# A change to a kernel

A Trainium2 kernel in raw Bass. Each change is traced through the code before it is run; then its result is given, and at the end why.

## The inputs

From the reference program:

~~~python
kernel_name = 'mk_vit_tower_d1_tok_img512_r4_b00faf'
~~~

The reference program's inputs, by name, type and shape:

~~~text
x: float32 [128, 2, 104, 104]
L0_tok_gamma: float32 [10, 104, 104]
L0_tok_beta: float32 [10, 104, 104]
L0_tok_W: float32 [128, 10, 8, 8]
L0_tok_b: float32 [128]
L0_attn_Wq: float32 [128, 128]
L0_attn_bq: float32 [128]
L0_attn_Wv: float32 [128, 128]
L0_attn_bv: float32 [128]
L0_attn_hyperplanes: float32 [17, 5]
L0_ffn_ln1_g: float32 [128]
L0_ffn_ln1_b: float32 [128]
L0_ffn_Wq: float32 [128, 128]
L0_ffn_bq: float32 [128]
L0_ffn_Wk: float32 [128, 128]
L0_ffn_bk: float32 [128]
L0_ffn_Wv: float32 [128, 128]
L0_ffn_bv: float32 [128]
L0_ffn_Wo: float32 [128, 128]
L0_ffn_bo: float32 [128]
L0_ffn_gate_W: float32 [128, 8]
L0_ffn_gate_b: float32 [8]
L0_ffn_W1: float32 [8, 128, 512]
L0_ffn_b1: float32 [8, 512]
L0_ffn_W2: float32 [8, 512, 128]
L0_ffn_b2: float32 [8, 128]
~~~

## The kernel

This version passes the check below. Parts that the changes do not touch are left out, as marked.

~~~python
from contextlib import ExitStack
import concourse.bass as bass
import numpy as np
from concourse import mybir
F32 = mybir.dt.float32
BF16 = mybir.dt.bfloat16
I32 = mybir.dt.int32
U32 = mybir.dt.uint32
ALU = mybir.AluOpType
ACT = mybir.ActivationFunctionType
AX = mybir.AxisListType
IMG, CH, SIDE, HP, PATCH = 128, 2, 104, 4, 8
GRID = SIDE // PATCH
T = GRID * GRID
# ... lines 15 to 34 left out
def after(eng, sem, value):
    if isinstance(value, int) and value <= 0:
        return
    eng.wait_ge(sem, value)
# ... lines 39 to 56 left out
def hold(pool, passed):
    pool.sem_inc(passed, 1)
# ... lines 59 to 61 left out
    def sem(self, name):
        if name not in self.sems:
            self.sems[name] = self.kept.enter_context(self.nc.semaphore(f"{self.stage}_{name}"))
        return self.sems[name]
# ... lines 66 to 104 left out
        self.which = [n.sb(f"which{p}", [1, SLOTS]) for p in range(2)]
        self.first_row = [n.sb(f"first_row{p}", [1, SLOTS]) for p in range(2)]
        self.tile_expert, self.tile_row = (n.sb(x, [1, SLOTS], I32) for x in ("tile_expert", "tile_row"))
def patch_tokens(nc, kept, ready, hT, ident, ximg, xblk, xpatch, gam, bet, wtok, btok):
# ... lines 109 to 120 left out
    with ExitStack() as ctx:
        n = Names(nc, ctx, "tok", kept)
        sem = n.sem
# ... lines 124 to 164 left out
        def scale(eng, ops, g, made):
# ... lines 166 to 169 left out
            for s, (x, j) in enumerate(((pat[i % NPT], j0), (low, j0), (low, j0 + 1), (top, j0), (top, j0 + 1))):
# ... lines 171 to 173 left out
                by = gam_sb[:, s, t0:t0 + m].rearrange("p (j o) -> p j o", o=1).broadcast_to([128, m, IMG])
                ops.tensor_tensor(out, x[:, j:j + m, :], by, ALU.mult).then_inc(sem(made), 1)
        with nc.Block() as block:
            @block.sync
            def _(sp):
                def load(i):
                    last = (i - 2) * NQ
                    after(sp, sem("by_pool"), scaled(last, True))
                    hold(sp, sem("pass"))
                    after(sp, sem("by_dve"), scaled(last, False))
                    hold(sp, sem("pass"))
# ... lines 185 to 195 left out
                for i in range(2, GRID):
                    load(i)
                    if i == GRID // 2:
                        for dst, src in ready.loads:
                            sp.dma_start(dst, src).then_inc(ready.loaded, 16)
# ... lines 201 to 287 left out
            def _(dve):
# ... lines 289 to 348 left out
                def evac(g):
                    i, j0, m = where(g)
                    dve.wait_ge(sem("done"), g + 1)
                    by = rb[:, :].rearrange("p (b o) -> p b o", o=1).broadcast_to([128, IMG, m])
# ... lines 353 to 362 left out
    def __init__(self, i, number, it=None):
        self.i, self.number, self.it = i, number, it
# ... lines 365 to 372 left out
    def has(self, d):
        return self.it is not None or 0 <= self.number + d < PAIRS
    def first(self, d):
        return self.it is None and self.number + d == 0
def steps(eng, lead, lag, loop0, step):
    count = (PAIRS - lead - loop0) // Step.UNROLL
    for i in range(-lead, loop0):
        step(Step(i, i))
    for i in range(loop0, loop0 + count * Step.UNROLL):
        step(Step(i, i, 0))
    for i in range(loop0 + count * Step.UNROLL, PAIRS + lag):
        step(Step(i, i))
def until(eng, sem, value, total):
    if isinstance(value, int):
        value = min(value, total)
    after(eng, sem, value)
def lsh_attention(nc, kept, fixed, ready, done_with, hT, ident, drams):
    scale = 1.0 / float(np.sqrt(E))
    den_dram, rec_dram, max_dram, std_dram = drams
    VC = 13
    with ExitStack() as ctx:
        n = Names(nc, ctx, "lsh", kept)
        sem = n.sem
        wq, sel, wv, hyp = fixed.wq, fixed.sel, fixed.wv, fixed.hyp
        col, mean_w, rest_one = fixed.col, fixed.mean_w, fixed.rest_one
        below = n.sb("below", [128, 1])
        cent = [n.sb(f"cent{p}", [128, N2]) for p in range(3)]
        sqr = n.sb("sqr", [128, N2])
        vrow = n.sb("vrow", [1, N2])
        vc, vneg, rstd, nwt, half3 = (n.sb(x, [N2 // VC, VC]) for x in ("vc", "vneg", "rstd", "nwt", "half3"))
        eps = n.sb("eps", [128, 1])
        nbits = n.sb("nbits", [N2 // VC, VC], I32)
        rsb = [n.sb(f"rsb{p}", [128, N2]) for p in range(2)]
        xh = [n.sb(f"xh{p}", [128, 2, TP]) for p in range(3)]
        qp = [n.sb(f"qp{p}", [128, 2, 2, TP]) for p in range(3)]
        bits = [n.sb(f"bits{p}", [128, 2, 2, TP], BF16) for p in range(2)]
        fac = n.sb("fac", [128, 4, 3 * T], BF16)
        scr = [[n.sb(f"scr{p}{im}", [128, 4, 3 * T]) for im in range(2)] for p in range(2)]
        nm = [n.sb(f"nm{im}", [128, 3, 32]) for im in range(2)]
        nmT = [n.sb(f"nmT{im}", [64, T]) for im in range(2)]
        nmb = [n.sb(f"nmb{im}", [128, 3, 4, T]) for im in range(2)]
        vm = [n.sb(f"vm{p}", [128, 2, H, 32]) for p in range(2)]
        vr = [n.sb(f"vr{p}", [128, 2, 2, 4, 32]) for p in range(2)]
        osb = [n.sb(f"osb{p}", [128, 2, N2]) for p in range(2)]
        den, rec = n.sb("den", [104, 26]), n.sb("rec", [104, 26])
        rbc = [n.sb(f"rbc{p}", [128, N2]) for p in range(2)]
        att = [n.sb(f"att{p}", [128, N2]) for p in range(2)]
        g0, g1, g2 = (n.ps(x, [128, 512]) for x in ("g0", "g1", "g2"))
        ps_s = n.ps("s", [128, 4, 512])
        ps_o = n.ps("o", [128, 512])
        LEAD, LAG, LOOP0 = 6, 3, 6
        def two(ap):
            return ap.rearrange("p (i t) -> p i t", t=T)
        def h_of(p):
            return hT[:, bass.ds(p * N2, N2)]
        with nc.Block() as block:
            @block.gpsimd
            def _(pool):
                for s in done_with:
                    pool.sem_clear(s)
            @block.vector
            def _(dve):
                for b in vr:
                    nc.vector.memset(b[:], 0.0).then_inc(sem("cleared"), 1)
                for b in xh:
                    nc.vector.memset(b[:, :, T:TP], 0.0)
                for b in (*qp, *bits):
                    nc.vector.memset(b[:].rearrange("p g i t -> p (g i) t")[:, :, T:TP], 0.0)
                for b in nm:
                    nc.vector.memset(b[:, :, 4:32], 0.0)
                for b in vm:
                    nc.vector.memset(b[:].rearrange("p i h d -> p (i h) d")[:, :, D + 1:32], 0.0)
                nc.vector.memset(half3[:], 1.5)
                nc.vector.memset(eps[:], EPS_LN)
                dve.wait_ge(sem("cleared"), len(vr))
                dve.wait_ge(fixed.loaded, 16 * len(fixed.loads))
                nc.vector.tensor_scalar(below[:], col[:, 2:3], -1.0, None, ALU.mult)
                for b in vm:
                    nc.vector.memset(b[:, :, :, D:D + 1], 1.0)
                for b in vr:
                    for im in range(2):
                        nc.vector.tensor_copy(b[:, im, :, :, D], rest_one[:])
# ... lines 455 to 480 stand in the diff
                    if s.has(-1):
                        p = s.mod(-1, 2)
                        sp.wait_ge(sem("osb"), 2 * i)
                        hold(sp, sem("pass"))
                        after(sp, sem("den"), 16 * (i - 2))
                        sp.dma_start(den_dram[p].rearrange("(j c) -> j c", j=4),
                                     osb[p][D:128:32].rearrange("j g t -> j (g t)")).then_inc(sem("den_st"), 16)
                        sp.wait_ge(sem("den_st"), 16 * i)
                        hold(sp, sem("pass"))
                        after(sp, sem("rec"), i - 1)
                        sp.dma_start(den[:], den_dram[p].rearrange("(r c) -> r c", c=26)).then_inc(sem("den"), 16)
                    if s.has(1):
                        store_max(s, 0)
                    if s.has(4):
                        p = s.mod(4, 2)
                        sp.wait_ge(sem("rs"), (i + 5) * NEWTON_OPS)
                        hold(sp, sem("pass"))
                        after(sp, sem(f"rsb{p}"), 16 * s.half(4))
                        sp.dma_start(std_dram[p, 0:N2].rearrange("(r c) -> r c", c=VC), rstd[:]).then_inc(sem("std_st"), 16)
                    if s.has(5):
                        sp.wait_ge(sem("vrow"), i + 6)
                        hold(sp, sem("pass"))
                        after(sp, sem("seed"), 3 * (i + 5))
                        sp.dma_start(vc[:], vrow[:]).then_inc(sem("vc"), 16)
                    if s.has(-1):
                        p = s.mod(-1, 2)
                        sp.wait_ge(sem("rec"), i)
# ... lines 508 to 515 stand in the diff
                        hold(sp, sem("pass"))
                        after(sp, sem("xh"), i + 3)
                        sp.dma_start(rsb[p][:], std_dram[p, 0:N2].rearrange("(o c) -> o c", o=1).broadcast_to(
                            [128, N2])).then_inc(sem(f"rsb{p}"), 16)
                    if s.has(-1):
                        p = s.mod(-1, 2)
                        sp.wait_ge(sem("rec_st"), 16 * i)
                        hold(sp, sem("pass"))
                        after(sp, sem("att"), i - 2)
                        for g in range(2):
                            sp.dma_start(rbc[p][64 * g:64 * g + 64, :], rec_dram[p].rearrange(
                                "(j g o t) -> g j o t", j=4, g=2, o=1)[g].broadcast_to([4, D, N2])).then_inc(
                                    sem(f"rbc{p}"), 16)
                    if s.has(1):
                        store_max(s, 1)
                steps(sp, LEAD, LAG, LOOP0, step)
            @block.tensor
            def _(pe):
                mm = nc.tensor.matmul
                def strips(x, w, sem_name):
                    for g in range(2):
                        for j in range(4):
                            at = slice(32 * j, 32 * j + 32)
                            mm(ps_s[:, j, g * T:(g + 1) * T], x[at, g, w, 0:128], x[at, g, w, 0:T], start=True, stop=True)
                    for g in range(2):
                        for j in range(4):
                            at = slice(32 * j, 32 * j + 32)
                            last = mm(ps_s[64 * g:64 * g + 64, j, 2 * T:3 * T], x[at, g, w, 128:TP], x[at, g, w, 0:T],
                                      start=True, stop=True)
                    last.then_inc(sem(sem_name), 1)
                def scores(s, im):
                    pe.wait_ge(sem("fe"), 2 * s.i + (3 + im))
                    strips(qp[s.mod(1, 3)], im, "s")
                def buckets(s, d, im):
                    p = s.i + d
                    pe.wait_ge(sem("bits"), 2 * p + 2)
                    after(pe, sem("stt"), 2 * p + im)
                    strips(bits[s.mod(d, 2)], im, "f")
                def weighted(s, d, im):
                    c, par = s.i + d, s.mod(d, 2)
                    pe.wait_ge(sem("exp"), 4 * c + (2 * im + 2))
                    pe.wait_ge(sem("ve"), c + 1)
                    after(pe, sem("osb"), 2 * c + im)
                    until(pe, sem("nmT"), 2 * s.i + (2 if im else 3), 2 * PAIRS)
                    p = scr[par][im]
                    for g in range(2):
                        for j in range(4):
                            mm(ps_o[32 * j:32 * j + 32, g * T:(g + 1) * T], vm[par][:, im, 4 * g + j, :],
                               p[:, j, g * T:(g + 1) * T], start=True, stop=False)
                        for j in range(4):
                            last = mm(ps_o[32 * j:32 * j + 32, g * T:(g + 1) * T], vr[par][:, im, g, j, :],
                                      p[:, j, 2 * T:3 * T], start=False, stop=True)
                    last.then_inc(sem("pv"), 1)
                def maxima(s, im):
                    p = s.i + 1
                    pe.wait_ge(sem("max"), 2 * p + (im + 1))
                    after(pe, sem("nmT"), 2 * p + im)
                    after(pe, sem("osb"), 2 * s.i + im)
                    for x in range(2):
                        mm(ps_o[32 * x:32 * x + 32, N2:N2 + 128], nm[im][:, x, :], ident[:], start=True, stop=True)
                    for x in range(2):
                        last = mm(ps_o[32 * x:32 * x + 32, N2 + 128:N2 + T], nm[im][:, 2, :],
                                  ident[:, 64 * x:64 * x + REM], start=True, stop=True)
                    last.then_inc(sem("mT"), 1)
                def project(s):
                    p, x = s.i + 3, xh[s.mod(3, 3)][:, :, 0:T]
                    pe.wait_ge(sem("xh"), p + 1)
                    until(pe, sem("bits"), 2 * p - 1, 2 * PAIRS)
                    mm(g0[:, 0:N2], wq[:, 0, :], x, start=True, stop=True).then_inc(sem("q"), 1)
                    until(pe, sem("bits"), 2 * p, 2 * PAIRS)
                    until(pe, sem("att"), s.i - 1, PAIRS)
                    mm(g1[:, 0:N2], wq[:, 1, :], x, start=True, stop=True).then_inc(sem("q"), 1)
                def mean(s):
                    after(pe, sem("vrow"), s.i + 6)
                    until(pe, sem("ve"), s.i + 2, PAIRS)
                    mm(g2[:, 0:N2], mean_w[:], h_of(s.i + 6), start=True, stop=True).then_inc(sem("mean"), 1)
                def values(s):
                    until(pe, sem("cent"), s.i + 6, PAIRS)
                    until(pe, sem("vrow"), s.i + 5, PAIRS)
                    pe.wait_ge(sem("xh"), s.i + 2)
                    x = xh[s.mod(1, 3)]
                    for im in range(2):
                        mm(g2[:, im * E:(im + 1) * E], x[:, im, 0:128], wv[:], start=True, stop=True)
                    for im in range(2):
                        for g in range(2):
                            last = mm(g2[64 * g:64 * g + 64, 2 * E + 64 * im:2 * E + 64 * im + 64], x[:, im, 128:TP],
                                      wv[:, 64 * g:64 * g + 64], start=True, stop=True)
                    last.then_inc(sem("v"), 1)
                def planes(s):
                    p, q = s.i + 2, qp[s.mod(2, 3)]
                    pe.wait_ge(sem("qe"), 2 * p + 2)
                    mm(g0[:, 0:N2], hyp[:], q[:, 0, :, 0:T], start=True, stop=True).then_inc(sem("hyp"), 1)
                    mm(g1[:, 0:N2], hyp[:], q[:, 1, :, 0:T], start=True, stop=True).then_inc(sem("hyp"), 1)
                def variance(s):
                    pe.wait_ge(sem("sq"), s.i + 6)
                    pe.wait_ge(sem("cent"), s.i + 6)
                    until(pe, sem("ve"), s.i + 2, PAIRS)
                    mm(g2[:, 0:N2], mean_w[:], sqr[:], start=True, stop=True).then_inc(sem("var"), 1)
                def numerators(s):
                    p, o = s.i - 2, osb[s.mod(-2, 2)]
                    pe.wait_ge(sem("osb"), 2 * p + 2)
                    until(pe, sem("bits"), 2 * s.i + 6, 2 * PAIRS)
                    until(pe, sem("att"), p, PAIRS)
                    for g in range(2):
                        last = mm(g1[:, 0:N2], sel[:, g, :], o[:, g, :], start=g == 0, stop=g == 1)
                    last.then_inc(sem("num"), 1)
                def step(s):
                    if s.has(1):
                        scores(s, 0)
                    if s.has(-1):
                        weighted(s, -1, 1)
                    if s.has(1):
                        values(s)
                    if s.has(2):
                        planes(s)
                    if s.has(1):
                        buckets(s, 1, 1)
                    if s.has(5):
                        variance(s)
                    if s.has(1):
                        maxima(s, 0)
                    if s.has(-2):
                        numerators(s)
                    if s.has(1):
                        scores(s, 1)
                    if s.has(0):
                        weighted(s, 0, 0)
                    if s.has(6):
                        mean(s)
                    if s.has(2):
                        buckets(s, 2, 0)
                    if s.has(3):
                        project(s)
                    if s.has(1):
                        maxima(s, 1)
                steps(pe, LEAD, LAG, LOOP0, step)
            @block.scalar
            def _(act):
                fn = nc.scalar.activation
                def exponentials(s, d, im, x):
                    i, p = s.i + d, scr[s.mod(d, 2)][im]
# ... lines 657 to 667 stand in the diff
                                                [64, 4 * T])).then_inc(sem(f"nmb{im}"), 16)
                def with_bias(s):
                    p, q = s.i + 3, qp[s.mod(3, 3)]
                    after(act, sem("s"), 2 * s.i + 2)
                    for g in range(2):
                        act.wait_ge(sem("q"), 2 * p + (g + 1))
                        fn(q[:, g, :, 0:T], two((g0, g1)[g][:, 0:N2]), ACT.Identity,
                           bias=col[:, g:g + 1]).then_inc(sem("qe"), 1)
                def same(s, d, im):
                    p = s.i + d
                    act.wait_ge(sem("f"), 2 * p + (im + 1))
                    after(act, sem("stt"), 2 * p + im)
                    fn(fac[:], ps_s[:, :, 0:3 * T], ACT.Relu, bias=col[:, 3:4], scale=2.0).then_inc(sem("fe"), 1)
                def square(s):
                    act.wait_ge(sem("cent"), s.i + 6)
                    after(act, sem("var"), s.i + 5)
                    fn(sqr[:], cent[s.mod(5, 3)][:], ACT.Square).then_inc(sem("sq"), 1)
                def v_row(s):
                    act.wait_ge(sem("var"), s.i + 6)
                    after(act, sem("vc"), 16 * (s.i + 5))
                    fn(vrow[:], g2[0:1, 0:N2], ACT.Identity, bias=eps[0:1, :]).then_inc(sem("vrow"), 1)
                def outputs(s, d, im):
                    c, o = s.i + d, osb[s.mod(d, 2)]
                    act.wait_ge(sem("pv"), 2 * c + (im + 1))
                    if im == 0:
                        after(act, sem("num"), c - 1)
                        after(act, sem("den_st"), 16 * (c - 1))
                    fn(o[:, :, im * T:(im + 1) * T], two(ps_o[:, 0:N2]), ACT.Copy).then_inc(sem("osb"), 1)
                def v_copy(s):
                    p, par = s.i + 1, s.mod(1, 2)
                    act.wait_ge(sem("v"), p + 1)
                    after(act, sem("pv"), 2 * p - 2)
                    fn(vm[par][:, :, :, 0:D], g2[:, 0:2 * E].rearrange("p (i h d) -> p i h d", i=2, d=D), ACT.Copy)
                    for g in range(2):
                        at = slice(64 * g, 64 * g + 64)
                        last = fn(vr[par][at, :, g, :, 0:D], g2[at, 2 * E:3 * E].rearrange(
                            "p (i h d) -> p i h d", i=2, d=D), ACT.Copy)
                    last.then_inc(sem("ve"), 1)
                def step(s):
# ... lines 707 to 713 stand in the diff
                    if s.has(1):
                        v_copy(s)
                    if s.has(0):
                        exponentials(s, 0, 0, 1)
                    if s.has(1):
                        same(s, 1, 1)
# ... lines 720 to 726 stand in the diff
                    if s.has(2):
                        same(s, 2, 0)
                    if s.has(0):
                        exponentials(s, 0, 1, 1)
                    if s.has(3):
                        with_bias(s)
                steps(act, LEAD, LAG, LOOP0, step)
            @block.vector
            def _(dve):
                def products(s, im):
                    p = s.i + 1
                    dve.wait_ge(sem("s"), 2 * p + (im + 1))
                    dve.wait_ge(sem("fe"), 2 * p + (im + 1))
                    after(dve, sem("pv"), 2 * p + (im - 3))
                    nc.vector.scalar_tensor_tensor(
                        scr[s.mod(1, 2)][im][:], fac[:], 30.0, ps_s[:, :, 0:3 * T], ALU.add, ALU.mult).then_inc(sem("stt"), 1)
                def row_max(s, im):
                    p = s.i + 1
                    dve.wait_ge(sem("stt"), 2 * p + (im + 1))
                    after(dve, sem("mT"), 2 * p + (im - 1))
                    nc.vector.tensor_reduce(
                        nm[im][:, :, 0:4].rearrange("p x j -> p j x"),
                        scr[s.mod(1, 2)][im][:, :, :].rearrange("p j (x t) -> p j x t", t=T), AX.X, ALU.max,
                        negate=True).then_inc(sem("max"), 1)
# ... lines 751 to 757 stand in the diff
                    after(dve, sem("sq"), s.i + 4)
                    after(dve, sem("xh"), s.i + 4)
                    nc.vector.tensor_tensor(cent[s.mod(6, 3)][:], h_of(s.i + 6), g2[:, 0:N2],
                                            ALU.subtract).then_inc(sem("cent"), 1)
                def signs(s):
                    p, b = s.i + 2, bits[s.mod(2, 2)]
                    after(dve, sem("f"), 2 * s.i + 2)
                    for g in range(2):
                        dve.wait_ge(sem("hyp"), 2 * p + (g + 1))
                        nc.vector.tensor_scalar(b[:, g, :, 0:T], two((g0, g1)[g][:, 0:N2]), below[:], 0.5,
                                                ALU.is_ge, ALU.subtract).then_inc(sem("bits"), 1)
                def normal(s):
                    p = s.mod(3, 2)
                    dve.wait_ge(sem(f"rsb{p}"), 16 * (s.half(3) + 1))
                    dve.wait_ge(sem("cent"), s.i + 4)
                    after(dve, sem("v"), s.i + 1)
                    nc.vector.tensor_tensor(xh[s.mod(3, 3)][:, :, 0:T], two(cent[s.mod(3, 3)][:]), two(rsb[p][:]),
                                            ALU.mult).then_inc(sem("xh"), 1)
                def guess(s):
                    nth = s.i + 5
                    dve.wait_ge(sem("vc"), 16 * (nth + 1))
                    after(dve, sem("rs"), nth * NEWTON_OPS)
                    after(dve, sem("std_st"), 16 * nth)
                    nc.vector.tensor_scalar(nbits[:], vc[:].bitcast(I32), 1, None,
                                            ALU.arith_shift_right).then_inc(sem("seed"), 1)
                    nc.vector.tensor_scalar(vneg[:], vc[:], -0.5, None, ALU.mult).then_inc(sem("seed"), 1)
                    dve.wait_ge(sem("seed"), 3 * nth + 1)
                    nc.vector.tensor_scalar(rstd[:].bitcast(I32), nbits[:], -1.0, RSQRT_MAGIC, ALU.mult,
                                            ALU.add).then_inc(sem("seed"), 1)
                def divide(s):
                    c, p = s.i - 2, s.mod(-2, 2)
                    dve.wait_ge(sem("num"), c + 1)
                    dve.wait_ge(sem(f"rbc{p}"), 32 * (s.half(-2) + 1))
                    after(dve, sem("hnew"), c - 1)
                    nc.vector.tensor_tensor(att[p][:], rbc[p][:], g1[:, 0:N2], ALU.mult).then_inc(sem("att"), 1)
                def reciprocals(s):
                    dve.wait_ge(sem("den"), 16 * s.i)
                    after(dve, sem("rec_st"), 16 * (s.i - 1))
                    nc.vector.reciprocal(rec[:], den[:]).then_inc(sem("rec"), 1)
                def step(s):
                    if s.has(1):
                        products(s, 0)
                        row_max(s, 0)
                    if s.has(2):
                        signs(s)
                    if s.has(1):
                        max_rows(s, 0)
                    if s.has(3):
                        normal(s)
                    if s.has(-2):
                        divide(s)
                    if s.has(-1):
                        reciprocals(s)
                    if s.has(1):
                        products(s, 1)
                        row_max(s, 1)
                    if s.has(6):
                        center(s)
                    if s.has(1):
                        max_rows(s, 1)
                    if s.has(5):
                        guess(s)
                steps(dve, LEAD, LAG, LOOP0, step)
            @block.gpsimd
            def _(pool):
                def less_max(s, im, x):
                    i, p = s.i, scr[s.mod(0, 2)][im]
                    pool.wait_ge(sem(f"nmb{im}"), 48 * (i + 1))
                    for j in (2 * x, 2 * x + 1):
                        v = p[:, j, :].rearrange("p (x t) -> p x t", t=T)
                        nc.gpsimd.tensor_tensor(v, v, nmb[im][:, :, j, :], ALU.add).then_inc(sem("sub"), 1)
                def newton(s):
                    nth = s.i + 4
                    pool.wait_ge(sem("seed"), 3 * nth + 3)
                    k = 0
                    for _ in range(3):
                        for dst, x, z, op in ((nwt, rstd, rstd, ALU.mult), (nwt, nwt, vneg, ALU.mult),
                                              (nwt, nwt, half3, ALU.add), (rstd, rstd, nwt, ALU.mult)):
                            nc.gpsimd.tensor_tensor(dst[:], x[:], z[:], op).then_inc(sem("rs"), 1)
                            k += 1
# ... lines 838 to 854 left out
def ffn_attention(nc, kept, fixed, plan, hT, ident, drams, sorted_dram, run, weights):
# ... lines 856 to 866 left out
    with ExitStack() as ctx:
        n = Names(nc, ctx, "att", kept)
        sem = n.sem
# ... lines 870 to 971 left out
        with nc.Block() as block:
            @block.sync
            def _(sp):
                def step(s):
# ... lines 976 to 985 left out
                    if s.has(-2):
                        p = s.mod(-2, 2)
                        sp.wait_ge(sem("rec_st"), 16 * (i - 1))
                        sp.dma_start(rb[p][:, :, :].rearrange("p g t -> p (g t)"),
                                     rec_dram[p].rearrange("(j o c) -> j o c", j=4, o=1).broadcast_to(
                                         [4, 32, 2 * N2])).then_inc(sem(f"rb{p}"), 16)
                    if s.has(4):
                        sp.wait_ge(sem("vrow"), i + 5)
                        hold(sp, sem("pass"))
                        after(sp, sem("vread"), i + 4)
                        sp.dma_start(vc[0:RV, 0:VC], vrow[:]).then_inc(sem("vc"), 16)
                    if s.has(-1):
                        p = s.mod(-1, 2)
                        sp.wait_ge(sem("den_st"), 16 * i)
                        hold(sp, sem("pass"))
                        after(sp, sem("rec"), i - 1)
                        sp.dma_start(den[:], den_dram[p].rearrange("(r c) -> r c", c=26)).then_inc(sem("den"), 16)
                    if s.has(3):
                        p = s.mod(3, 2)
                        sp.wait_ge(sem("rs"), (i + 4) * NEWTON_OPS)
                        hold(sp, sem("pass"))
# ... lines 1007 to 1010 left out
                        hold(sp, sem("pass"))
                        until(sp, sem("xh"), i + 2, PAIRS)
                        sp.dma_start(rsb[p][:], std_dram[p, 0:N2].rearrange("(o c) -> o c", o=1).broadcast_to(
                            [128, N2])).then_inc(sem(f"rsb{p}"), 16)
                    if i == 2 * PAIRS // 3:
                        sp.wait_ge(sem("h1"), PAIRS // 2)
                        for dst, src in weights:
                            sp.dma_start(dst, src).then_inc(sem("weights"), 16)
# ... lines 1019 to 1283 left out
            def _(dve):
# ... lines 1285 to 1325 left out
                def per_token(x):
                    return x.rearrange("p (c o) -> p c o", o=1).broadcast_to([128, 3, NE])
                def per_expert(x):
                    return x.rearrange("p (o e) -> p o e", o=1).broadcast_to([128, 3, NE])
# ... lines 1330 to 1388 left out
                def scaled_late(s):
# ... lines 1390 to 1392 left out
                    tt_(rows[p][:, :, 0:E], yl[p][:, 0:YW].rearrange("p (c e) -> p c e", c=3)[:, :, 0:E],
                        rstd[:, VC:NV].rearrange("p (c o) -> p c o", o=1).broadcast_to([128, 3, E]),
# ... lines 1395 to 1463 left out
            def _(pool):
# ... lines 1465 to 1474 left out
                def scaled(s):
# ... lines 1476 to 1478 left out
                    nc.gpsimd.tensor_tensor(rows[p][:, :, 0:E],
                                            yl[s.mod(-5, 3)][:, 0:YW].rearrange("p (c e) -> p c e", c=3)[:, :, 0:E],
                                            rstd[:, VC:NV].rearrange("p (c o) -> p c o", o=1).broadcast_to([128, 3, E]),
# ... lines 1482 to 1484 left out
                def scatter(s):
# ... lines 1486 to 1490 left out
                    hold(pool, sem("pass"))
# ... lines 1492 to 1513 left out
                hold(pool, sem("pass"))
# ... lines 1515 to 1529 left out
def experts(nc, kept, plan, col, ident, sorted_dram, out, w1_dram, weights):
# ... lines 1531 to 1533 left out
    with ExitStack() as ctx:
        n = Names(nc, ctx, "moe", kept)
        sem = n.sem
# ... lines 1537 to 1546 left out
        def has(s):
            return not isinstance(s, int) or 0 <= s < SLOTS
        with nc.Block() as block:
            @block.sync
            def _(sp):
                def load(s, k):
# ... lines 1553 to 1556 left out
                    hold(sp, sem("pass"))
# ... lines 1558 to 1566 left out
            def _(pool):
                def step(s, c, turn):
                    pool.wait_ge(sem("ys"), s + 1)
                    hold(pool, sem("pass"))
# ... lines 1571 to 1641 left out
            def _(dve):
                loaded = {}
                def hidden(s, p, c):
# ... lines 1645 to 1647 left out
                    nc.vector.tensor_tensor(pre[p][:], ps_h[p][:, :].rearrange("p (f t) -> p f t", f=FC),
                                            b1_sb[:, bass.ds(e * FC, FC)].rearrange("p (f o) -> p f o", o=1).broadcast_to(
# ... lines 1650 to 1669 left out
def tower(nc, a, out):
    den_dram = nc.dram_tensor("denominators", [2, 8 * N2], F32).ap()
    rec_dram = nc.dram_tensor("reciprocals", [2, 8 * N2], F32).ap()
    max_dram = nc.dram_tensor("maxima", [2, 2, 32, T], F32).ap()
    std_dram = nc.dram_tensor("deviations", [2, 2 * N2], F32).ap()
    sorted_dram = nc.dram_tensor("t_sorted", [SORTED_ROWS, ROW], F32).ap()
    with ExitStack() as ctx:
# ... lines 1677 to 1689 left out
        with ExitStack() as short:
# ... lines 1691 to 1693 left out
            lsh_attention(nc, ctx, first, second, used, hT, ident, (den_dram, rec_dram, max_dram, std_dram))
# ... lines 1695 to 1716 left out
def layout(v):
# ... lines 1718 to 1745 left out
    return {
# ... lines 1747 to 1757 left out
        "gate_w": v["L0_ffn_gate_W"], "gate_b": np.broadcast_to(v["L0_ffn_gate_b"], (128, NE)),
# ... lines 1759 to 1761 left out
        "b2": np.broadcast_to(v["L0_ffn_b2"].reshape(1, -1), (128, NE * E)),
# ... lines 1763 to 1775 left out
~~~

## The check

Each version is built for the chip and then run in the instruction-level simulator with its race detector on. The run must end, and the outputs must be finite and agree with the reference within bounds. A version can fail by a data race, a semaphore race, a deadlock, NaN or inf, wrong values, a read of memory that it has not written, or a refusal by the build. The simulator fills memory that was never written with NaN and refuses most reads of bytes that still belong to an earlier tile. The race detector takes semaphore waits and drains, with what follows from them, as order. Queue order serves between TensorE's matmuls and transposes, except in the row-tile case below; on another engine it does not order a compute instruction's write after an earlier compute instruction's read, whatever the distance. It also counts as data races, when nothing orders them, two engines on one PSUM bank and 32-partition quadrant, reads included; two matmuls from different row tiles of one tiling mode into one bank and quadrant; and two Pool instructions in which different Q7 cores both read or both write the same 16 partitions, the cores being counted from each operand's start partition. A wait on an engine's compute instruction covers its earlier compute instructions. Most reads of SBUF or PSUM bytes last written under another tensor's name are refused, padding included.

## Change 1, to the kernel above

~~~diff
--- before.py
+++ after.py
@@ -455,26 +455,14 @@
         with nc.Block() as block:
             @block.sync
             def _(sp):
-                def keys_max(s, d, im):
-                    p = s.i + d
-                    after(sp, sem("sub"), 8 * p + (4 * im - 4))
-                    hold(sp, sem("pass"))
-                    sp.wait_ge(sem("m_st"), 16 * (2 * p + (im + 1)))
-                    src = max_dram[im]
-                    sp.dma_start(nmb[im][:, 0:2, :, :].rearrange("p g j t -> p (g j t)"),
-                                 src[:, 0:4, :].rearrange("g j t -> g (j t)").rearrange(
-                                     "(o g) c -> o g c", o=1).broadcast_to([128, 2, 4 * T])).then_inc(
-                                         sem(f"nmb{im}"), 16)
                 def store_max(s, im):
                     p = s.i + 1
                     sp.wait_ge(sem("nmT"), 2 * p + (im + 1))
                     hold(sp, sem("pass"))
                     after(sp, sem(f"nmb{im}"), 48 * p)
-                    sp.dma_start(max_dram[im].rearrange("g j t -> (g j) t"), nmT[im][:]).then_inc(sem("m_st"), 16)
+                    sp.dma_start(max_dram[im].rearrange("g j t -> (g j) t"), nmT[im][:]).then_inc(sem(f"m_st{im}"), 16)
                 def step(s):
                     i = s.i
-                    if s.has(0):
-                        keys_max(s, 0, 1)
                     if 0 <= i - PAIRS // 2 < len(ready.loads):
                         dst, src = ready.loads[i - PAIRS // 2]
                         sp.dma_start(dst, src).then_inc(ready.loaded, 16)
@@ -508,8 +496,6 @@
                         hold(sp, sem("pass"))
                         after(sp, sem("att"), i - 2)
                         sp.dma_start(rec_dram[p].rearrange("(r c) -> r c", c=26), rec[:]).then_inc(sem("rec_st"), 16)
-                    if s.has(1):
-                        keys_max(s, 1, 0)
                     if s.has(4):
                         p = s.mod(4, 2)
                         sp.wait_ge(sem("std_st"), 16 * (i + 5))
@@ -657,11 +643,15 @@
                     act.wait_ge(sem("sub"), 8 * i + (4 * im + 2 * x + 2))
                     fn(p[:, 2 * x:2 * x + 2, :], p[:, 2 * x:2 * x + 2, :], ACT.Exp,
                        scale=scale).then_inc(sem("exp"), 1)
-                def rest_max(s, d, im):
+                def keys_max(s, d, im):
                     p = s.i + d
                     after(act, sem("sub"), 8 * p + (4 * im - 4))
                     hold(act, sem("pass"))
-                    act.wait_ge(sem("m_st"), 16 * (2 * p + (im + 1)))
+                    act.wait_ge(sem(f"m_st{im}"), 16 * (p + 1))
+                    nc.scalar.dma_start(nmb[im][:, 0:2, :, :].rearrange("p g j t -> p (g j t)"),
+                                        max_dram[im][:, 0:4, :].rearrange("g j t -> g (j t)").rearrange(
+                                            "(o g) c -> o g c", o=1).broadcast_to([128, 2, 4 * T])).then_inc(
+                                                sem(f"nmb{im}"), 16)
                     for g in range(2):
                         nc.scalar.dma_start(nmb[im][64 * g:64 * g + 64, 2, :, :].rearrange("p j t -> p (j t)"),
                                             max_dram[im][g, 0:4, :].rearrange("(o j) t -> o (j t)", o=1).broadcast_to(
@@ -707,7 +697,7 @@
                     if s.has(5):
                         square(s)
                     if s.has(0):
-                        rest_max(s, 0, 1)
+                        keys_max(s, 0, 1)
                         exponentials(s, 0, 0, 0)
                     if s.has(-1):
                         outputs(s, -1, 1)
@@ -720,7 +710,7 @@
                     if s.has(5):
                         v_row(s)
                     if s.has(1):
-                        rest_max(s, 1, 0)
+                        keys_max(s, 1, 0)
                     if s.has(0):
                         exponentials(s, 0, 1, 0)
                         outputs(s, 0, 0)
@@ -751,7 +741,7 @@
                 def max_rows(s, im):
                     p = s.i + 1
                     dve.wait_ge(sem("mT"), 2 * p + (im + 1))
-                    after(dve, sem("m_st"), 16 * (2 * p + (im - 1)))
+                    after(dve, sem(f"m_st{im}"), 16 * p)
                     nc.vector.tensor_copy(nmT[im][:], ps_o[0:64, N2:N2 + T]).then_inc(sem("nmT"), 1)
                 def center(s):
                     dve.wait_ge(sem("mean"), s.i + 7)
~~~

### Trace

1. Hunks in order.
 - sync: `keys_max` is deleted (DMA of `max_dram[im]` to `nmb[im][:, 0:2]`, waits on `sub` and `m_st`). `store_max` now increments `m_st{im}`. The call `keys_max(s, 0, 1)` is gone.
 - sync: the call `keys_max(s, 1, 0)` is gone.
 - scalar: `rest_max` becomes `keys_max`. It waits on `m_st{im}` for 16(p+1) and issues the 0:2 DMA before its two DMAs of block 2.
 - scalar: both call sites are renamed in place.
 - vector: `max_rows` waits on `m_st{im}` for 16p.
 - Touched: `nmT`, `nmb`, `max_dram`, `m_st0`, `m_st1`, `nmb0`, `nmb1`. No PSUM or SBUF allocation changes.

2. Count of `nmb{im}`. Per pair there is one DMA of 16 into `nmb[im][:, 0:2]` and two of 16 into block 2, for g = 0 and 1: 48. Pool's `pool.wait_ge(sem(f"nmb{im}"), 48 * (i + 1))` and the store's 48p both assume 48, and both are whole-pair totals. Could the three DMAs in flight on one semaphore satisfy a wait too early? Only the full 48 satisfies either wait, so all 3x16 increments must have landed. Pair p+1's increments cannot fill in for pair p's: its issue waits for Pool's subtractions of pair p, which follow Pool's own wait.

3. Count of `m_st{im}`. `store_max(s, im)` runs once per im per step with p = i+1, starting at i = -1 (p = 0). After pair p, `m_st{im}` is 16(p+1).
 - First pair: `keys_max(s, 1, 0)` at i = -1 has p = 0 and waits `m_st0` >= 16. `keys_max(s, 0, 1)` at i = 0 has p = 0 and waits `m_st1` >= 16.
 - Middle, p = 10: both wait for 176, which is eleven stores of that im.
 - Last, p = PAIRS-1: the wait is 16·PAIRS, exactly the total stored. No wait exceeds its supply.

4. Does `nmT[im]` get overwritten while its store reads it? In `max_rows`, pair p waits for `m_st{im}` >= 16p, which is stores 0..p-1 complete. At p = 0 `after` skips the wait and there is no earlier reader. The old values 16(2p-1) for im 0 and 16(2p) for im 1 demanded the same store, number p-1 of that im. That hazard is covered.

5. Could `max_dram[im]` be overwritten before the readers finish? Store p waits for `nmb{im}` >= 48p, so all three reads of pair p-1 have landed, including the one moved to scalar. Write after write: those reads were issued only after `act.wait_ge(sem(f"m_st{im}"), 16 * (p + 1))` for p-1, so store p-1 had landed too. The moved read has the same wait before it, which orders it after its own store.

6. Could `nmb[im][:, 0:2]` be overwritten while Pool reads it? Before pair p's DMAs, `after(act, sem("sub"), 8 * p + (4 * im - 4))` stands. Each `less_max` gives 2 increments, and im 0 with x = 0,1 then im 1 with x = 0,1 gives 8 a pair. For im 0, pair p-1 is finished at 8p-4; for im 1 at 8p. For p = 1 these are 4 and 8, the values waited for. Pool's step order is in lines left out, but the deleted sync block used the same thresholds for the same blocks, and `exponentials` waits on 8i + 4im + 2x + 2, which spells out that order. The three DMAs write disjoint areas: 0:2 on all partitions, block 2 on partitions 0:64, block 2 on 64:128.

7. Semaphore races. Could `m_st{im}` rise past a pending wait by an unordered increment? Store p+1 waits for `nmb{im}` >= 48(p+1), which needs scalar's DMAs for p, issued after scalar's wait at 16(p+1). It also waits for `nmT` 2(p+1)+im+1, which DVE reaches only after its own wait at 16(p+1). Thus each increment follows every wait on the previous value. On `nmb{im}`, pair p's increments follow `m_st{im}` at 16(p+1), hence store p's issue, hence that queue's wait at 48p; Pool's wait at 48p is behind the `sub` wait. `pass` receives increments from both engines, as before, and no printed line waits on it.

8. Order lost with the deleted sync waits. Sync no longer waits itself for `sub` 8i and 8i+4, nor for `m_st`. Remaining sync DMAs, one by one:
 - den store: `osb` 2i for its source and `den` 16(i-2) for den_dram[p]'s previous read.
 - `den[:]` load: `den_st` 16i and `rec` i-1.
 - reciprocals store: `rec` i and `att` i-2; DVE's `divide` waited for both `rbc` loads, which read the same rec_dram slot.
 - `rbc` load: `rec_st` 16i and `att` i-2.
 - deviations store: `rs` (i+5)·NEWTON_OPS and `rsb{p}` for the slot's previous reader.
 - `rsb` load: `std_st` 16(i+5) and `xh` i+3, which covers pair i+2, the last user of that slot.
 - `vc` load: `vrow` i+6 and `seed` 3(i+5).
 - `ready.loads`: written into the second set. No printed line in this stage reads them, and the allocation is left out.
 None of the printed buffers relied on `sub` or `m_st`.

9. Order lost to scalar or DVE. Old scalar waits counted stores of both im. The new one counts only one, but store (p, im) carries `nmT` >= 2p+im+1 through sync's wait, so DVE's progress is still inherited. For `ps_o`, shared by PE, ACT and DVE, the order runs over `mT`, `nmT`, `osb` and `pv`: `maxima` waits on `osb` 2i+im, and `weighted` waits on `nmT` 2i+3 or 2i+2. Those lines are untouched, so no bank conflict appears.

10. Deadlock? Scalar at step i start needs `m_st1` 16(i+1), from sync's end of step i-1, and `sub` 8i, from Pool's pair i-1. Sync at step i end needs `nmb1` 48(i+1), from scalar's start of step i. Sync's `store_max(s, 0)` in step i needs `nmb0` 48(i+1), from scalar's `keys_max(s, 1, 0)` in step i-1, which needs `m_st0` 16(i+1) from sync's step i-1. Each dependency goes to earlier work. Scalar's waits stand where `rest_max` had equal demands, and sync has only lost waits. Start: at i = -1 `store_max` 0 has no `nmb` wait, so the chain begins.

11. Legality. `nc.scalar.dma_start` is a plain fp32 HWDGE copy without cast or accumulate. The Trainium skill's page on DMA bandwidth and descriptors assigns plain copies to SP and ACT. The destination is [128, 2·4·T], with partition as dim 0, and the source broadcasts over 128: the old expression with `src` written out. Bytes `max_dram[im][:, 0:4]` are all written by the [64, T] store. One semaphore is added net (`m_st` out, `m_st0` and `m_st1` in). The total over all stages cannot be formed from the print, against 256 in hardware. A leftover user of plain `m_st` appears in no printed line.

12. Weighing. No printed buffer loses an ordering, counts match at first, middle and last pairs, and scalar waits for no more than before. The riskiest new access is scalar's read of `max_dram[im]` against the next sync store. It is closed by `after(sp, sem(f"nmb{im}"), 48 * p)` on one side and the `m_st{im}` wait on the other. The forecast is a pass, with the unseen semaphore total and Pool step as remaining doubt.

Verdict before the run: it passes the check (chance of passing: 91 in 100).

### Result

The version passed the check.

## Why change 1 passed

A near version failed with a semaphore race:

~~~text
SemaphoreRace: SP (I-2123) increments semaphore 148:lsh_m_st from 16 to 32 and is not ordered after Activation (I-14322)'s wait for it >= 16, which can be met by SP (I-2108) (incremented it to 16) and also by this update: on hardware the wait may pass after either.
~~~

From that version to this one:

~~~diff
--- before.py
+++ after.py
@@ -461,5 +461,5 @@
                     hold(sp, sem("pass"))
                     after(sp, sem(f"nmb{im}"), 48 * p)
-                    sp.dma_start(max_dram[im].rearrange("g j t -> (g j) t"), nmT[im][:]).then_inc(sem("m_st"), 16)
+                    sp.dma_start(max_dram[im].rearrange("g j t -> (g j) t"), nmT[im][:]).then_inc(sem(f"m_st{im}"), 16)
                 def step(s):
                     i = s.i
@@ -648,5 +648,5 @@
                     after(act, sem("sub"), 8 * p + (4 * im - 4))
                     hold(act, sem("pass"))
-                    act.wait_ge(sem("m_st"), 16 * (2 * p + (im + 1)))
+                    act.wait_ge(sem(f"m_st{im}"), 16 * (p + 1))
                     nc.scalar.dma_start(nmb[im][:, 0:2, :, :].rearrange("p g j t -> p (g j t)"),
                                         max_dram[im][:, 0:4, :].rearrange("g j t -> g (j t)").rearrange(
@@ -742,5 +742,5 @@
                     p = s.i + 1
                     dve.wait_ge(sem("mT"), 2 * p + (im + 1))
-                    after(dve, sem("m_st"), 16 * (2 * p + (im - 1)))
+                    after(dve, sem(f"m_st{im}"), 16 * p)
                     nc.vector.tensor_copy(nmT[im][:], ps_o[0:64, N2:N2 + T]).then_inc(sem("nmT"), 1)
                 def center(s):
~~~

The riskiest point is what may meet scalar's wait for a `max_dram` store. The deleted sync `keys_max` carried `sp.wait_ge(sem("m_st"), 16 * (2 * p + (im + 1)))`, so sync issued no further store until the previous one had landed. That kept one shared count unambiguous.

The near version lost this wait but kept `m_st`. At p = 0, neither `after(sp, sem(f"nmb{im}"), 48 * p)` nor DVE's `after(dve, sem("m_st"), 16 * (2 * p + (im - 1)))` holds anything for im = 1. Store (0, 1) could therefore be in flight with store (0, 0) while scalar waited for 16. The message names these increments: SP I-2108 to 16, and SP I-2123 from 16 to 32, not ordered after Activation's wait I-14322.

Here `.then_inc(sem(f"m_st{im}"), 16)` gives each im its own count. The next store on that count is pair p+1 of the same im. It waits for `nmb{im}` at 48(p+1), all three loads of pair p, which scalar issues only after `act.wait_ge(sem(f"m_st{im}"), 16 * (p + 1))`. DVE's wait for 16(p+1) precedes the `nmT` increment which that store also awaits.

The deciding rule is in the message. The Trainium skill's DMA page adds that two DMAs in flight on one semaphore can fill each other's count.

On a chip. No chip run of this version is shown, and a pass in the simulator leaves that open.

The trace in hindsight. The forecast was right. Step 7 decided it: store p+1 needs `nmb{im}` at 48(p+1), hence scalar's wait at 16(p+1), and `nmT`, hence DVE's wait at 16(p+1). Recounted, both hold. Steps 2 to 6 also stand: 3 x 16 = 48, 16 x 11 = 176 at p = 10, and 8p-4 and 8p for `sub`.



The trace did not say that the deleted sync wait on `m_st` had kept the stores apart, which is why one count no longer sufficed. Step 6 leaned partly on Pool's left-out step order, step 8 on the left-out allocation for `ready.loads`, and step 11 on an unseen semaphore total. The passing run settles these for the check only.

To carry over. When a wait on a DMA's completion semaphore moves from the issuing queue to another engine, check whether that queue can now have two DMAs in flight on the same semaphore. Each later increment must be ordered after every wait on the lower value, or after the increments that such a wait counts (as the deleted sync wait ensured), from the first pair on, where `after` skips values of zero or less.
